# A change to a kernel

A Trainium2 kernel in raw Bass. Each change is traced through the code before it is run; then its result is given, and at the end why.

## The inputs

From the reference program:

~~~python
kernel_name = 'mk_rec_standalone_d1_rec_r8_6bdfae'
_drawn_inputs = setup_inputs
def setup_inputs(seed: int=0):
    np.random.seed(seed)
    _w = jnp.asarray
    def _rec_inputs():
        import jax
        import jax.numpy as jnp
        _rk = jax.random.key(seed)
        r_M = -0.00340659 + 1.00146 * jax.random.normal(jax.random.fold_in(_rk, 1), (512, 512), jnp.float32)
        r_mask = jax.random.bernoulli(jax.random.fold_in(_rk, 2), 0.8999, (1, 512, 6250))
        return (r_M, r_mask)
    r_M, r_mask = _rec_inputs()
    def _L0_rec_setup():
        import jax, jax.numpy as jnp
        import numpy as np
        HEADS = 8
        DIM_HEADS = 64
        LN_EPS = 1e-05
        def layer_norm(x):
            mu = jnp.mean(x, axis=-1, keepdims=True)
            var = jnp.var(x, axis=-1, keepdims=True)
            return (x - mu) / jnp.sqrt(var + LN_EPS)
        key = jax.random.key(seed)
        ks = jax.random.split(key, 12)
        e, n, M_dim, d = (256, 6250, 512, 256)
        inner = HEADS * DIM_HEADS
        s = lambda fan: 1.0 / np.sqrt(fan)
        return {'M': jax.random.normal(ks[0], (e, M_dim), jnp.float32), 'x': jax.random.normal(ks[1], (n, d), jnp.float32), 'mask': jax.random.bernoulli(ks[2], 0.9, (1, e, n)), 'Wq': jax.random.normal(ks[3], (inner, M_dim), jnp.float32) * s(M_dim), 'Wkv': jax.random.normal(ks[4], (2 * inner, d), jnp.float32) * s(d), 'bkv': jax.random.normal(ks[5], (2 * inner,), jnp.float32) * 0.01, 'Wo': jax.random.normal(ks[6], (M_dim, inner), jnp.float32) * s(inner), 'bo': jax.random.normal(ks[7], (M_dim,), jnp.float32) * 0.01, 'W1': jax.random.normal(ks[8], (4 * M_dim, M_dim), jnp.float32) * s(M_dim), 'b1': jax.random.normal(ks[9], (4 * M_dim,), jnp.float32) * 0.01, 'W2': jax.random.normal(ks[10], (M_dim, 4 * M_dim), jnp.float32) * s(4 * M_dim), 'b2': jax.random.normal(ks[11], (M_dim,), jnp.float32) * 0.01}
    _L0_rec_all = _L0_rec_setup()
    _L0_rec_in = {k: v for k, v in _L0_rec_all.items() if k in ('x', 'Wq', 'Wkv', 'bkv', 'Wo', 'bo', 'W1', 'b1', 'W2', 'b2')}
    del _L0_rec_all
    return {'r_M': r_M, 'r_mask': r_mask, 'L0_rec_x': _L0_rec_in['x'], 'L0_rec_Wq': _L0_rec_in['Wq'], 'L0_rec_Wkv': _L0_rec_in['Wkv'], 'L0_rec_bkv': _L0_rec_in['bkv'], 'L0_rec_Wo': _L0_rec_in['Wo'], 'L0_rec_bo': _L0_rec_in['bo'], 'L0_rec_W1': _L0_rec_in['W1'], 'L0_rec_b1': _L0_rec_in['b1'], 'L0_rec_W2': _L0_rec_in['W2'], 'L0_rec_b2': _L0_rec_in['b2']}
def setup_inputs(seed=0):
    import zlib
    import numpy as np
    out = dict(_drawn_inputs(seed))
    spreads = {}
    factors = {'L0_rec_bkv': 5.271, 'L0_rec_bo': 5.614, 'L0_rec_b1': 8.0, 'L0_rec_b2': 6.723}
    for name, (base, spread) in spreads.items():
        noise = np.random.default_rng([zlib.crc32(name.encode()), seed]).standard_normal(out[name].shape)
        drawn = base * np.exp(spread * noise) if base else spread * noise
        out[name] = jnp.asarray(drawn.astype(out[name].dtype))
    for name, factor in factors.items():
        out[name] = (out[name] * factor).astype(out[name].dtype)
    return out
~~~

## The kernel

This version passes the check below. Parts that the changes do not touch are left out, as marked.

~~~python
import math
from contextlib import ExitStack
import concourse.bass as bass
from concourse import mybir
from concourse.alu_op_type import AluOpType as ALU
ACT = mybir.ActivationFunctionType
F32 = mybir.dt.float32
F32R = mybir.dt.float32r
BF16 = mybir.dt.bfloat16
U8 = mybir.dt.uint8
P = 128
E = 512
N = 6250
D = 256
DM = 512
INNER = 512
HEADS = 8
DH = 64
FF = 2048
QT = E // P
PAIRS = HEADS // 2
U = 2 * QT
KT = 7
CHUNK = KT * P
CHUNKS = -(-N // CHUNK)
NPAD = CHUNKS * CHUNK
HALF = CHUNK // 2
# ... lines 28 to 30 left out
MC = DM // P
BIG = 2.0 ** 100
EPS = 1e-5
SCALE = DH ** -0.5
TERMS = ((0, 0), (0, 1), (1, 0))
RING = 3
TWICE = 3
KEYS_RING = 1
QUAD = 4
# ... lines 40 to 61 stand in the diff
     'S E0 E1 Z K H L X B1',
     'S U3 E0 E1 U4 X M0 Q',
     'S U5 E0 E1 U6 X B0'),
    ('S U7 V0 E0 V1 E1 X M1',
     'S E0 E1 Z K H L X B1',
     'S V2 E0 V3 E1 X M0',
     'S E0 V4 E1 X B0'),
)
def chunk_schedule(first, last):
# ... lines 71 to 77 stand in the diff
                    step = (kind, p, t)
                elif kind == "E":
                    step = (kind, p, (t, i))
                elif kind == "X":
                    step = (kind, p, t - 1) if t else (kind, p - 1, QT - 1)
                elif kind == "V":
                    step = (kind, 0, i)
                elif kind == "N":
                    if last:
                        continue
                    step = ("V", 1, i)
                elif kind == "U":
# ... lines 90 to 95 stand in the diff
                    step = (kind, p + 1, i)
                elif kind in "MB":
                    step = (kind, p - i, i)
                elif kind == "Z":
                    step = (kind, p - 1, i)
# ... lines 101 to 119 stand in the diff
        def sb(name, shape, dt, where=ctx):
            return where.enter_context(nc.sbuf_tensor(name, shape, dt))
        def psum(name, shape):
            return ctx.enter_context(nc.psum_tensor(name, shape, F32))
        def sem(name):
            return ctx.enter_context(nc.semaphore(name))
        slot = psum("slot", [P, RING, 2, 512])
        tail = psum("tail", [P, 2, 512])
        tp, outT = tail[:, 0], tail[:, 1]
        ident = sb("ident", [P, P], F32)
        q2 = [sb("q2_hi", [P, PAIRS, E], F32R), sb("q2_lo", [P, PAIRS, E], F32R)]
        acc = sb("acc", [P, PAIRS, QT, P], F32)
        bk_sb = sb("bk_sb", [P, PAIRS], F32)
        bv_sb = sb("bv_sb", [P, PAIRS], F32)
# ... lines 134 to 139 left out
        total = sb("total", [P, PAIRS, U], F32)
        inv = sb("inv", [P, PAIRS, U], F32)
# ... lines 142 to 151 left out
        val = sb("val", [P, KT + TWICE, INNER], F32, att)
        outT_sb = sb("outT_sb", [P, E], F32, att)
        late = att.enter_context(ExitStack())
        x_late = sb("x_late", [P, DC, HALF], F32, late)
        late.close()
        prob = sb("prob", [P, 2, 2, CHUNK], F32, att)
        st = sb("st", [P, 2, QUAD, 2 * KT, 2 * LANES], F32, att)
        moved = att.enter_context(ExitStack())
        pt = sb("pt", [P, 4, QUAD, 2 * KT, 2 * LANES], F32, moved)
# ... lines 161 to 176 left out
        at, start = {}, 0
# ... lines 178 to 181 left out
        def late(name, shape, dt):
            taken[0] += 4 * math.prod(shape[1:])
            return sb(name, shape, dt)
        def up_to(place):
# ... lines 186 to 201 stand in the diff
        stats = late("stats", [P, QT, 6], F32)
        meanvar = late("meanvar", [P, QT, 2], F32)
        var_eps = late("var_eps", [P, QT], F32)
        rstd = late("rstd", [P, QT], F32)
        shift = late("shift", [P, QT], F32)
        up_to("st0")
        hid = late("hid", [P, 2, E], F32)
        hid2 = [late("hid_hi", [P, 2, E], F32R), late("hid_lo", [P, 2, E], F32R)]
# ... lines 210 to 218 left out
        x_in, mask_in, bk_in, bias_in = sem("x_in"), sem("mask_in"), sem("bk_in"), sem("bias_in")
        wo_in, mres_in = sem("wo_in"), sem("mres_in")
        w1_in, w2_in = [sem("w1_in0"), sem("w1_in1")], [sem("w2_in0"), sem("w2_in1")]
        out_done = sem("out_done")
        zeroed, ident_ready = sem("zeroed"), sem("ident_ready")
# ... lines 224 to 226 left out
        filled = [sem(f"filled{j}") for j in range(RING)]
        drained = [sem(f"drained{j}") for j in range(RING)]
        q_filled, q_copied = sem("q_filled"), sem("q_copied")
        qhi_done, qlo_done, khi_done = sem("qhi_done"), sem("qlo_done"), sem("khi_done")
        k0_hi, klo_done = sem("k0_hi"), sem("klo_done")
        lower_ready = sem("lower_ready")
        exp_done = sem("exp_done")
        xposed = sem("xposed")
        landed = [sem(f"landed{b}") for b in range(4)]
        v_filled, v_copied = sem("v_filled"), sem("v_copied")
        f_filled, acc_added = sem("f_filled"), sem("acc_added")
        pv_done = sem("pv_done")
        outT_copied = sem("outT_copied")
# ... lines 240 to 247 stand in the diff
        w1hi, w1lo, w2hi, w2lo = sem("w1hi_s"), sem("w1lo_s"), sem("w2hi_s"), sem("w2lo_s")
        hid_filled, hidhi, hid_f32, hidlo = sem("hid_filled"), sem("hidhi_s"), sem("hid_f32"), sem("hidlo_s")
        shift_ready, var_kept = sem("shift_ready"), sem("var_kept")
        var_ready, rstd_ready = sem("var_ready"), sem("rstd_ready")
        invT_filled, invT_copied, half_done, half_scaled = sem("invT_filled"), sem("invT_copied"), sem("half_done"), sem("half_scaled")
        down_done, z_ready = sem("down_done"), sem("z_ready")
        def in_register(eng, value):
            return value if isinstance(value, int) else eng.to_reg(value)
# ... lines 256 to 259 left out
        def val_at(kt, parity):
            return kt if kt < TWICE and parity else TWICE + kt
# ... lines 262 to 266 left out
        def pair_no(c, p):
            return c * PAIRS + p
        def is_past(n, bound):
            return not isinstance(n, int) or n >= bound
        def unit_use(c, p, t, h):
            at = 2 * t + h + (1 if t >= 2 else 0)
            before = 3 * pair_no(c, p) + at // RING + (1 if at % RING == 0 else 0)
            if isinstance(c, int) and c == CHUNKS - 1 and p == PAIRS - 1 and t >= 2 and at % RING == KEYS_RING:
                before -= 1
            return at % RING, before
        def keys_use(n):
# ... lines 278 to 283 stand in the diff
            for c in range(CHUNKS):
                body(c, chunk_schedule(c == 0, c == CHUNKS - 1), c % 2)
        def hidden_tiles(eng, body):
# ... lines 287 to 299 left out
        def per_head(stat, p):
            v = stat[:, p, :].rearrange("p (h t) -> p t h", h=2)
            return v.unsqueeze(3).to_broadcast([P, QT, 2, DH])
        def head(p, h):
            start = P * (p % PAIRS) + DH * h
            return slice(start, start + DH)
        def m_bank(t):
# ... lines 307 to 319 stand in the diff
            return kst[part][:, p % 2, b * HALF:b * HALF + HALF]
        block = ctx.enter_context(nc.Block())
        @block.sync
        def _(sp):
            sp.dma_start(wk_raw0[:], wk[:, :, :P]).then_inc(wk_in[0], 16)
            for b in range(2):
                cols = slice(b * HALF, b * HALF + HALF)
                sp.dma_start((x_raw, x_late)[b][:], x[0, :, :, cols]).then_inc(x0_in[b], 16)
# ... lines 328 to 336 left out
            sp.dma_start(bv_sb[:], bv).then_inc(bias_in, 16)
            sp.dma_start(b1_sb[:], b1).then_inc(bias_in, 16)
            def body(c, sched, parity):
                for kind, p, i in sched:
# ... lines 341 to 347 stand in the diff
                        if isinstance(n, int) and n < 2:
                            sp.wait_ge(q_filled, PAIRS if n else 1)
# ... lines 350 to 356 stand in the diff
                                             st[LANES * a:LANES * a + LANES, i, b]).then_inc(landed[buf], 16)
                    if kind == "R":
                        taken = in_register(sp, x_taken(c) + i)
# ... lines 360 to 362 left out
                        src = x[c + 1] if isinstance(c, int) else x[bass.ds(c + 1, 1)].rearrange("a p k n -> (a p) k n")
                        sp.dma_start(x_raw[:], src[:, :, i * HALF:i * HALF + HALF]).then_inc(x_in, 16)
                    if kind == "Q":
                        lowered = in_register(sp, (c + 1) * QT)
                        sp.wait_ge(zeroed, 2)
                        sp.wait_ge(lower_ready, lowered)
                        src = mask[c + 1] if isinstance(c, int) else mask[bass.ds(c + 1, 1)].rearrange("a p k n -> (a p) k n")
                        sp.dma_start(mask_raw[:], src).then_inc(mask_in, 16)
# ... lines 371 to 389 stand in the diff
                    for taken in (w1hi, w1lo, w2hi, w2lo):
                        sp.wait_ge(taken, i - 1 + j)
                    sp.dma_start(w1_raw[:, j], w1[bass.ds(i + j, 1)].rearrange("a p k n -> (a p) k n")).then_inc(w1_in[j], 16)
# ... lines 393 to 398 left out
        def _(pool):
            nc.gpsimd.memset(ident[:], 0.0).then_inc(zeroed, 1)
# ... lines 401 to 416 left out
            def body(c, sched, parity):
                final = isinstance(c, int) and c == CHUNKS - 1
# ... lines 419 to 421 left out
                for kind, p, i in sched:
# ... lines 423 to 454 left out
                    if kind == "J":
                        half = slice(i * HALF, i * HALF + HALF)
                        read, made = in_register(pool, keys_use(pair_no(c, PAIRS - 1)) + 1), in_register(pool, KT * (c + 1))
# ... lines 458 to 466 left out
                    if kind == "S" and p == PAIRS - 1 and not final:
                        j, before = unit_use(c, p, i, 1)
# ... lines 469 to 472 left out
                        pool.wait_ge(drained[j], read)
                        lower_tile(i)
                    if kind == "O" and i == 0:
                        pool.wait_ge(wo_in, 16)
                        pool.wait_ge(v_filled, KT * CHUNKS)
                        nc.gpsimd.tensor_copy(wo2[0][:], wo_raw[:]).then_inc(wohi, 1)
# ... lines 479 to 490 stand in the diff
                pool.wait_ge(var_ready, before + t + 1)
                nc.gpsimd.tensor_scalar(var_eps[:, t:t + 1], meanvar[:, t, 1:2], EPS, None, ALU.add).then_inc(var_kept, 1)
                pool.wait_ge(var_kept, before + t + 1)
                nc.gpsimd.tensor_tensor(rstd[:, t:t + 1], var_eps[:, t:t + 1], minus_half[:], ALU.pow).then_inc(rstd_ready, 1)
                pool.wait_ge(rstd_ready, before + t + 1)
                nc.gpsimd.tensor_scalar(shift[:, t:t + 1], meanvar[:, t, 0:1], rstd[:, t:t + 1], -1.0, ALU.mult, ALU.mult).then_inc(shift_ready, 1)
            chunks(pool, body)
            def hidden_lo(i, j):
                pool.wait_ge(hidhi, i + j + 1)
                nc.gpsimd.tensor_tensor(hid_split(i + j, j, 1), hid[:, j], hid_split(i + j, j, 0), ALU.subtract).then_inc(hidlo, 1)
# ... lines 501 to 504 left out
        def _(act):
# ... lines 506 to 510 left out
            for b in range(2):
                cols = slice(b * HALF, b * HALF + HALF)
# ... lines 513 to 529 left out
            def body(c, sched, parity):
                for kind, p, i in sched:
# ... lines 532 to 539 left out
                    if kind == "V":
                        own = c + p
# ... lines 542 to 547 left out
                    if kind == "U" and i % 2 == 1:
                        own = i // 2
# ... lines 550 to 556 left out
                    if kind == "H":
                        act.wait_ge(filled[KEYS_RING], keys_use(n) + 1)
                        if is_past(n, 2):
                            act.wait_ge(klo_done, n - 1)
                        nc.scalar.activation(k_raw[:].rearrange("p (b n) -> p b n", b=2), slot[:, KEYS_RING, :, :HALF],
                                             ACT.Identity, bias=bk_sb[:, p % PAIRS:p % PAIRS + 1]).then_inc(drained[KEYS_RING], 1)
                    if kind == "C":
                        act.wait_ge(pv_done, KT * (n + 1))
                        if isinstance(n, int) and n == 0:
                            act.wait_ge(qlo_done, PAIRS)
                        if is_past(n, 1):
# ... lines 568 to 580 stand in the diff
                            act.wait_ge(wk_lo, 2)
                        if isinstance(n, int) and n < 2:
                            act.wait_ge(q_filled, PAIRS if n else 1)
# ... lines 584 to 590 stand in the diff
                                              st[LANES * a:LANES * a + LANES, i, b]).then_inc(landed[buf], 16)
                    if kind == "Z":
# ... lines 593 to 604 stand in the diff
                        down_weights_hi(0, 0)
                    if kind == "s":
                        layer_scale(p, 0, m_ready)
                    if kind == "m":
                        act.wait_ge(mT_filled, p + 1)
                        nc.scalar.copy(mT2[0][:, :, P * p:P * p + P], m_bank(p)).then_inc(mThi, 1)
            def up_weights_hi(n, j):
                act.wait_ge(w1_in[j], (n - j) * 8 + 16)
                nc.scalar.copy(w12[0][:, j], w1_raw[:, j]).then_inc(w1hi, 1)
# ... lines 614 to 636 left out
        def _(dve):
# ... lines 638 to 643 left out
            for b in range(2):
                cols = slice(b * HALF, b * HALF + HALF)
# ... lines 646 to 657 left out
            nc.vector.scalar_tensor_tensor(out=q2[1][:, 0], in0=first_q, scalar=-SCALE, in1=q2[0][:, 0],
                                           op0=ALU.mult, op1=ALU.subtract).then_inc(qlo_done, 1)
            dve.wait_ge(wq_hi, 2)
            nc.vector.tensor_tensor(wq2[1][:], wq_raw[:], wq2[0][:], ALU.subtract).then_inc(wq_lo, 1)
            dve.wait_ge(zeroed, 2)
            def body(c, sched, parity):
                final = isinstance(c, int) and c == CHUNKS - 1
                for kind, p, i in sched:
                    n = pair_no(c, p)
                    if kind == "S":
                        masks = taken = None
                        if p == 0 and (i == 0 or not final):
# ... lines 670 to 681 stand in the diff
                            if h == 0 and taken is not None:
                                dve.wait_ge(stats_kept, taken)
                            dve.wait_ge(filled[j], written)
                            nc.vector.tensor_tensor_reduce(
                                out=prob[:, i % 2, h].rearrange("p (b n) -> p b n", b=2),
                                in0=slot[:, j, :, :HALF], in1=lower[:, i].rearrange("p (b n) -> p b n", b=2),
                                scale=1.0, scalar=negmax_old[:, p, u:u + 1], op0=ALU.add, op1=ALU.min,
                                accum_out=negmax[:, p, u:u + 1]).then_inc(drained[j], 1)
                    if kind == "X":
# ... lines 691 to 741 stand in the diff
                        down_weights_lo(0, 0)
                    if kind == "m":
# ... lines 744 to 754 stand in the diff
                nc.vector.tensor_tensor(w12[1][:, j], w1_raw[:, j], w12[0][:, j], ALU.subtract).then_inc(w1lo, 1)
            def down_weights_lo(n, j):
                dve.wait_ge(w2hi, n + 1)
                nc.vector.tensor_tensor(w2_split(n, j, 1), w2_raw[:, j], w2_split(n, j, 0), ALU.subtract).then_inc(w2lo, 1)
# ... lines 759 to 766 left out
                    down_weights_lo(n + 1, 1 - j)
            hidden_tiles(dve, hidden_hi)
# ... lines 769 to 775 stand in the diff
                for n, (a, b, k) in enumerate(terms):
                    last = nc.tensor.matmul(dst, stationary(a, k), moving(b, k), start=(n == 0), stop=(n == len(terms) - 1))
                return last
            def split(width):
                return [(a, b, k) for a, b in TERMS for k in range(width)]
            def keys_half(p, j, b):
                return products(slot[:, j, b, :HALF], lambda a, k: wk2[a][:, k, P * p:P * p + P],
                                lambda m, k: x2[m][:, k, b * HALF:b * HALF + HALF], split(DC))
# ... lines 784 to 806 left out
            def bank_plan(c, sched):
                plan, last = {}, None
                for step in sched:
                    if step[0] in "VF" and not v_in_outT(c, step[1], step[2]):
                        plan[step], last = last, step
                return plan
            def tp_free(c, before):
                if before is None and isinstance(c, int) and c == 0:
                    pe.wait_ge(q_copied, 2)
                    return
                if before is None:
                    pe.wait_ge(v_copied, KT * c + 1)
                elif before[0] == "V":
# ... lines 820 to 825 stand in the diff
                banks = bank_plan(c, sched)
                for step in sched:
                    kind, p, i = step
                    n = pair_no(c, p)
                    if kind == "S":
                        if isinstance(c, int) and c == 0 and i == 0:
                            pe.wait_ge(qlo_done, p + 1)
                        if i == 0 and is_past(n, 1):
# ... lines 834 to 846 left out
                    if kind == "U":
                        own, half = i // 2, i % 2
# ... lines 849 to 859 left out
                    if kind == "V":
# ... lines 861 to 869 left out
                        products(outT if v_in_outT(c, p, i) else tp, lambda a, k: x2[a][:, k, P * i:P * i + P], lambda m, k: wv2[m][:, k],
                                 split(DC)).then_inc(v_filled, 1)
                    if kind == "K":
                        pe.wait_ge(drained[KEYS_RING], keys_use(n))
# ... lines 874 to 878 left out
                        for b in range(2):
                            if p == PAIRS and b == 1:
                                pe.wait_ge(xlo_ready, x_taken(c + 1))
# ... lines 882 to 892 stand in the diff
                            pe.wait_ge(v_copied, KT * c + i + 1)
                        first_buf = move_buf(p, 0)
# ... lines 895 to 926 stand in the diff
                        pe.wait_ge(m_ready, p + 1)
                        if p == 3:
                            pe.wait_ge(mTlo, 1)
                        for k in range(MC):
                            last = nc.tensor.transpose(m_bank(p)[:, k], norm[:, p, P * k:P * k + P], ident[:])
# ... lines 932 to 941 left out
                    if kind == "F":
                        if isinstance(n, int) and n == 0:
                            pe.wait_ge(ident_ready, 1)
                        tp_free(c, banks[step])
                        pe.wait_ge(outT_copied, n + 1)
# ... lines 947 to 963 stand in the diff
                        if p == 0:
                            project(i, 0, 2)
                        elif p == 1:
# ... lines 967 to 1048 left out
~~~

## The check

Each version is built for the chip and then run in the instruction-level simulator with its race detector on. The run must end, and the outputs must be finite and agree with the reference within bounds. A version can fail by a data race, a semaphore race, a deadlock, NaN or inf, wrong values, a read of memory that it has not written, or a refusal by the build. The simulator fills memory that was never written with NaN and refuses most reads of bytes that still belong to an earlier tile. The race detector takes semaphore waits and drains, with what follows from them, as order. Queue order serves between TensorE's matmuls and transposes, except in the row-tile case below; on another engine it does not order a compute instruction's write after an earlier compute instruction's read, whatever the distance. It also counts as data races, when nothing orders them, two engines on one PSUM bank and 32-partition quadrant, reads included; two matmuls from different row tiles of one tiling mode into one bank and quadrant; and two Pool instructions in which different Q7 cores both read or both write the same 16 partitions, the cores being counted from each operand's start partition. A wait on an engine's compute instruction covers its earlier compute instructions. Most reads of SBUF or PSUM bytes last written under another tensor's name are refused, padding included.

## Change 1, to the kernel above

~~~diff
--- before.py
+++ after.py
@@ -40,22 +40,32 @@
 LANES = P // QUAD
 PAIR_LANDED = 16 * QUAD * QUAD
 ROUNDS = (
-    ('S E0 E1 W0 W1 W2 W3 X M1 R0',
+    ('S E0 E1 W0 W1 W2 W3 X M1 R0 I0',
      'S E0 V1 E1 Z K H L X B1',
      'S E0 E1 F W4 W5 W6 C A X M0 Q',
      'S E0 E1 V2 X B0'),
     ('S E0 E1 W0 W1 W2 W3 X M1',
      'S E0 V3 E1 Z K H L X B1',
      'S E0 E1 F W4 W5 W6 C A X M0',
-     'S E0 E1 V4 X B0 I0'),
+     'S E0 E1 V4 X B0 I1'),
     ('S E0 V5 E1 W0 W1 X M1',
      'S E0 V6 E1 Z K H J0 L X B1',
-     'S E0 E1 F W2 W3 W4 A X R1 I1 M0',
+     'S E0 E1 F W2 W3 W4 A X R1 M0',
      'S E0 E1 W5 W6 C X B0 J1'),
     ('S E0 E1 W0 W1 W2 W3 X M1',
-     'S E0 E1 Z F K H L A X B1 O0',
-     'S E0 E1 W4 W5 W6 C X M0 O1',
+     'S E0 E1 Z F K H L A X B1',
+     'S E0 E1 W4 W5 W6 C X M0',
      'S E0 E1 N0 X B0'),
+)
+LAST = (
+    ('S E0 V5 E1 W0 W1 X M1',
+     'S E0 V6 E1 Z K H L X B1',
+     'S E0 E1 F W2 W3 W4 A i0 X I2 M0',
+     'S E0 E1 W5 v0 W6 d0 X D0 B0'),
+    ('S E0 E1 W0 W1 W2 W3 i0 X M1',
+     'S E0 E1 Z v0 W4 W5 W6 d0 X D0 B1 O0',
+     'S E0 E1 w0 i1 X M0',
+     'S E0 E1 w1 v1 X B0'),
 )
 FIRST = (
     ('S U2 E0 E1 X M1 R0',
@@ -71,7 +81,8 @@
     out = []
     for p in range(PAIRS):
         for t in range(QT):
-            for word in (FIRST if first and p < len(FIRST) else ROUNDS)[p][t].split():
+            table = FIRST if first and p < len(FIRST) else LAST if last and p >= PAIRS - len(LAST) else ROUNDS
+            for word in table[p % len(table)][t].split():
                 kind, i = word[0], int(word[1:] or 0)
                 step = (kind, p, i)
                 if kind == "S":
@@ -90,6 +101,10 @@
                     step = (kind, 0, i)
                 elif kind in "WC":
                     step = (kind, p - 2, i)
+                elif kind == "w":
+                    step = (kind, p - 1, i)
+                elif kind in "ivdD":
+                    step = (kind, p - 2 + i, (0, 1))
                 elif kind in "FA":
                     step = (kind, p - 3, i)
                 elif kind in "KHL":
@@ -101,19 +116,15 @@
                 if first and step[1] < 0 or last and (kind in "JRQ" or step[1] == PAIRS) or not last and kind in "IO":
                     continue
                 out.append(step)
-                if kind == "A" and last and step[1] >= 0:
-                    out.append(("N", step[1], 0))
     if last:
         a, b = PAIRS - 2, PAIRS - 1
-        first, second = (("W", a, kt) for kt in range(KT)), (("X", b, 3), ("M", b, 1), ("B", b, 1), ("Z", b, 0), ("I", b, 2))
-        out.extend([("F", 1, 0), ("A", 1, 0), ("N", 1, 0), ("i", a, 0), ("P", a, (0, 1)), *first, *second])
-        out.extend([("G", 0, 0), ("T", 0, 0), ("G", 1, 0), ("T", 1, 0), ("v", a, 0), ("D", 0, 0), ("D", 1, 0), ("d", a, (0, 1))])
-        out.extend([("Y", 0, 0), ("Y", 0, 1), ("i", b, 0), ("v", b, 0), ("P", b, (0,)), ("w", b, 0), ("d", b, (0,))])
-        out.extend([("Y", 1, 0), ("Y", 1, 1), ("c", 0, 0), ("c", 1, 0), ("c", 2, 0), ("Y", 2, 0), ("Y", 2, 1), ("P", b, (1,)), ("w", b, 1)])
-        out.extend([("l", 0, 0), ("s", 0, 0), ("l", 1, 0), ("e", 0, 0), ("d", b, (1,)), ("s", 1, 0), ("m", 0, 0)])
-        out.extend([("Y", 0, 2), ("Y", 0, 3), ("m", 1, 0), ("e", 1, 0), ("Y", 1, 2), ("Y", 1, 3), ("Y", 2, 2), ("Y", 2, 3), ("e", 2, 0)])
-        out.extend([("u", 0, 0), ("u", 1, 0), ("l", 2, 0), ("s", 2, 0), ("l", 3, 0), ("s", 3, 0), ("r", 0, 0), ("r", 1, 0)])
-        out.extend([("m", 2, 0), ("m", 3, 0), ("u", 0, 1), ("u", 1, 1), ("r", 2, 0), ("r", 3, 0)])
+        out.extend([("X", b, 3), ("M", b, 1), ("d", a, (0, 1)), ("B", b, 1), ("D", a, (0, 1)), ("Z", b, 0), ("O", b, 1), ("I", b, 3)])
+        out.extend([*(("Y", 0, t) for t in range(QT)), ("i", b, 0), ("v", b, 0), ("w", b, 0), ("d", b, (0,)), ("D", b, (0,))])
+        out.extend([*(("Y", 1, t) for t in range(QT)), ("c", 0, 0), ("c", 1, 0), ("c", 2, 0), ("Y", 2, 0), ("Y", 2, 1), ("w", b, 1)])
+        out.extend([("l", 0, 0), ("s", 0, 0), ("l", 1, 0), ("d", b, (1,)), ("s", 1, 0), ("D", b, (1,)), ("e", 0, 0), ("m", 0, 0)])
+        out.extend([("m", 1, 0), ("Y", 2, 2), ("Y", 2, 3), ("l", 2, 0), ("s", 2, 0), ("e", 1, 0), ("l", 3, 0), ("s", 3, 0), ("e", 2, 0)])
+        out.extend([("u", 0, 0), ("u", 1, 0), ("r", 0, 0), ("r", 1, 0), ("m", 2, 0), ("m", 3, 0), ("u", 0, 1), ("u", 1, 1)])
+        out.extend([("r", 2, 0), ("r", 3, 0)])
     return out
 def build(nc, x, mask, mt, mn, wq, wk, wv, bk, bv, wo, bo, w1, b1, w2, b2, out):
     with ExitStack() as ctx:
@@ -186,16 +197,18 @@
             if at[place] > taken[0]:
                 sb(f"kept_{place}", [P, at[place] - taken[0]], U8)
             taken[0] = at[place]
-        wo_raw = late("wo_raw", [P, PAIRS, DM], F32)
-        wo2 = [late("wo_hi", [P, PAIRS, DM], F32R), late("wo_lo", [P, PAIRS, DM], F32R)]
+        with ExitStack() as same:
+            wo_raw = sb("wo_raw", [P, PAIRS, DM], F32, same)
+        wo_lo = late("wo_lo", [P, PAIRS, DM], F32R)
+        ao2 = [late("ao_hi", [P, PAIRS, E], F32R), late("ao_lo", [P, PAIRS, E], F32R)]
+        wo2 = [late("wo_hi", [P, PAIRS, DM], F32R), wo_lo]
         w1_raw = late("w1_raw", [P, 2, MC, P], F32)
         w2_raw = late("w2_raw", [P, 2, DM], F32)
-        ao2 = [late("ao_hi", [P, PAIRS, E], F32R), late("ao_lo", [P, PAIRS, E], F32R)]
-        invT_sb = late("invT_sb", [P, 2, E], F32)
+        b2_sb = late("b2_sb", [P, DM], F32)
         up_to("x_raw")
         m_res = late("m_res", [P, QT, DM], F32)
+        invT_sb = late("invT_sb", [P, E], F32)
         bo_sb = late("bo_sb", [P, DM], F32)
-        b2_sb = late("b2_sb", [P, DM], F32)
         up_to("prob")
         w12 = [late("w1_hi", [P, 2, MC, P], F32R), late("w1_lo", [P, 2, MC, P], F32R)]
         w2_hi = late("w2_hi", [P, 2, DM], F32R)
@@ -240,8 +253,8 @@
         acc_scaled = sem("acc_scaled")
         drop_ready, alpha_ready = sem("drop_ready"), sem("alpha_ready")
         total_scaled, stats_kept = sem("total_scaled"), sem("stats_kept")
-        inv_ready, norm_ready = sem("inv_ready"), sem("norm_ready")
-        aoT_filled, aohi, aolo = sem("aoT_filled"), sem("aohi_s"), sem("aolo_s")
+        inv_ready, stayed = sem("inv_ready"), sem("stayed")
+        aohi, aolo = sem("aohi_s"), sem("aolo_s")
         wohi, wolo, mres_ready = sem("wohi_s"), sem("wolo_s"), sem("mres_ready")
         proj_done, m_ready, ln_step, mres2 = sem("proj_done"), sem("m_ready"), sem("ln_step"), sem("mres2")
         mT_filled, mThi, mTlo = sem("mT_filled"), sem("mThi_s"), sem("mTlo_s")
@@ -278,6 +291,12 @@
             return 3 * (n - 1) + 1
         def move_buf(p, g):
             return 2 * (p % 2) + g
+        def moved_in_place(c, p):
+            return c == CHUNKS - 1 and p == PAIRS - 1
+        def turns(c, p):
+            return ((1, 2), (3,)) if moved_in_place(c, p) else ((0, 1, 2), (3,))
+        def landed_by(c, p):
+            return PAIR_LANDED * moves(c, p) - (16 * QUAD if moved_in_place(c, p) else 0)
         def moves(c, p):
             return 2 * c + p // 2 + 1
         def chunks(eng, body):
@@ -307,13 +326,17 @@
             bank = (outT, slot[:, 2, 1], tp, outT)[t]
             return bank.rearrange("p (k n) -> p k n", k=MC)
         def out_bank(p):
-            return outT if p == PAIRS - 2 else tp
+            return tp if p == PAIRS - 1 else outT
+        def row_bank(p):
+            return slot[:, 2, 0] if p == PAIRS - 1 else tp
         def halves_of(parts):
             return slice(parts[0] * E // 2, (parts[-1] + 1) * E // 2)
         def by_quadrant(t, order):
             return t.rearrange(f"p ({order}) -> p a t i", a=QUAD, t=2, i=LANES)
-        def gather_bank(p):
-            return slot[:, 2, p % 2]
+        def splits(p, parts):
+            return p + parts[0] + 1
+        def scaled(p, parts):
+            return 2 * p + parts[-1] + 1
         def by_head(t):
             return t.rearrange("p t (h d) -> p t h d", h=2)
         def key_half(p, b, part):
@@ -341,7 +364,7 @@
                     if kind == "M":
                         n, buf = pair_no(c, p), move_buf(p, i)
                         read = in_register(sp, KT * (n - 1)) if is_past(n, 2) else None
-                        written = in_register(sp, QT * n + 2 * i + 2)
+                        written = in_register(sp, 2 * (QT * n + 2 * i + 2))
                         sp.wait_ge(wv_lo, 1)
                         if isinstance(n, int) and n == 0:
                             sp.wait_ge(wk_lo, 2)
@@ -350,7 +373,7 @@
                         if read is not None:
                             sp.wait_ge(pv_done, read)
                         sp.wait_ge(xposed, written)
-                        for turn in (0, 1, 2):
+                        for turn in turns(c, p)[0]:
                             for a in (0, 2, 1, 3):
                                 b = (a + turn) % QUAD
                                 sp.dma_start(pt[LANES * b:LANES * b + LANES, buf, a],
@@ -371,19 +394,22 @@
                     if kind == "I" and i == 0:
                         sp.wait_ge(xlo_ready, 2 * CHUNKS)
                         sp.wait_ge(lower_ready, CHUNKS * QT)
+                        sp.dma_start(m_res[:, :QT - 1], mn[:, :QT - 1]).then_inc(mres_in, 16)
+                    if kind == "I" and i == 1:
                         sp.wait_ge(pv_done, KT * PAIRS * (CHUNKS - 1))
-                        sp.dma_start(m_res[:], mn).then_inc(mres_in, 16)
-                        sp.dma_start(bo_sb[:], bo.to_broadcast([P, DM])).then_inc(bias_in, 16)
-                        sp.dma_start(b2_sb[:], b2.to_broadcast([P, DM])).then_inc(bias_in, 16)
-                    if kind == "I" and i == 1:
+                        sp.dma_start(m_res[:, QT - 1:], mn[:, QT - 1:]).then_inc(mres_in, 16)
+                        sp.dma_start(bo_sb[:], bo.to_broadcast([P, DM])).then_inc(mres_in, 16)
+                    if kind == "I" and i == 2:
                         sp.wait_ge(filled[KEYS_RING], keys_use(pair_no(c, PAIRS - 1)) + 1)
                         sp.dma_start(wo_raw[:], wo).then_inc(wo_in, 16)
-                    if kind == "I" and i == 2:
-                        sp.wait_ge(v_filled, KT * CHUNKS)
+                    if kind == "I" and i == 3:
                         sp.wait_ge(klo_done, PAIRS * CHUNKS - 1)
+                        for j, used in unit_use(c, p, QT - 1, 0), unit_use(c, p, QT - 1, 1):
+                            sp.wait_ge(filled[j], used + 1)
                         for j in range(2):
                             sp.dma_start(w1_raw[:, j], w1[j]).then_inc(w1_in[j], 16)
                             sp.dma_start(w2_raw[:, j], w2[j]).then_inc(w2_in[j], 16)
+                        sp.dma_start(b2_sb[:], b2.to_broadcast([P, DM])).then_inc(bias_in, 16)
             chunks(sp, body)
             with sp.Fori(2, FT - 1, 2) as i:
                 for j in range(2):
@@ -479,12 +505,20 @@
                         pool.wait_ge(wohi, 1)
                         nc.gpsimd.tensor_tensor(wo2[1][:], wo_raw[:], wo2[0][:], ALU.subtract).then_inc(wolo, 1)
                     if kind == "O" and i == 1:
-                        pool.wait_ge(mres_in, 16)
-                        pool.wait_ge(bias_in, 16 * 4)
+                        pool.wait_ge(mres_in, 16 * 3)
                         nc.gpsimd.tensor_tensor(m_res[:], m_res[:], bo_sb[:].unsqueeze(1).to_broadcast([P, QT, DM]), ALU.add).then_inc(mres_ready, 1)
+                    if kind == "M" and moved_in_place(c, p):
+                        n = pair_no(c, p)
+                        pool.wait_ge(pv_done, KT * (n - 1))
+                        pool.wait_ge(xposed, 2 * (QT * n + 2 * i + 2))
+                        for a in range(QUAD):
+                            own = slice(LANES * a, LANES * a + LANES)
+                            nc.gpsimd.tensor_copy(pt[own, move_buf(p, i), a], st[own, i, a]).then_inc(stayed, 1)
+                            pool.wait_ge(stayed, QUAD * i + a + 1)
                     if kind == "l":
                         inv_deviation(p, 0)
                     if kind == "r":
+                        pool.wait_ge(bias_in, 16 * 3)
                         pool.wait_ge(m_ready, p + 1)
                         nc.gpsimd.tensor_tensor(m_res[:, p], norm[:, p], b2_sb[:], ALU.add).then_inc(mres2, 1)
             def inv_deviation(t, before):
@@ -568,13 +602,10 @@
                             act.wait_ge(f_filled, n)
                         nc.scalar.copy(outT_sb[:].rearrange("p (g t a i) -> p g a t i", g=2, a=QUAD, t=2),
                                        outT.rearrange("p (g a t i) -> p g a t i", g=2, a=QUAD, t=2)).then_inc(outT_copied, 1)
-                    if kind == "T":
-                        act.wait_ge(aoT_filled, p + 1)
-                        nc.scalar.activation(ao2[0][:, p], gather_bank(p), ACT.Identity, bias=bv_sb[:, p:p + 1]).then_inc(aohi, 1)
                     if kind == "B":
                         buf = move_buf(p, i)
                         read = in_register(act, KT * (n - 1)) if is_past(n, 2) else None
-                        written = in_register(act, QT * n + 2 * i + 2)
+                        written = in_register(act, 2 * (QT * n + 2 * i + 2))
                         act.wait_ge(zeroed, 2)
                         if isinstance(n, int) and n == 0:
                             act.wait_ge(wv_lo, 1)
@@ -584,7 +615,7 @@
                         if read is not None:
                             act.wait_ge(pv_done, read)
                         act.wait_ge(xposed, written)
-                        for turn in (3,):
+                        for turn in turns(c, p)[1]:
                             for a in (0, 2, 1, 3):
                                 b = (a + turn) % QUAD
                                 act.dma_start(pt[LANES * b:LANES * b + LANES, buf, a],
@@ -593,12 +624,14 @@
                         act.wait_ge(drop_ready, n + 1)
                         nc.scalar.activation(alpha[:, p % PAIRS], drop[:, p % PAIRS], ACT.Exp).then_inc(alpha_ready, 1)
                     if kind == "v":
-                        act.wait_ge(invT_filled, p - PAIRS + 3)
-                        nc.scalar.copy(invT_sb[:, p % 2], gather_bank(p)).then_inc(invT_copied, 1)
+                        act.wait_ge(invT_filled, p + 1)
+                        if p > 0:
+                            act.wait_ge(half_scaled, 2 * p)
+                        nc.scalar.copy(invT_sb[:], row_bank(p)).then_inc(invT_copied, 1)
                     if kind == "d":
-                        cols, made = halves_of(i), p + i[0] + 1
-                        act.wait_ge(half_scaled, made - 1)
-                        nc.scalar.activation(ao2[0][:, p, cols], outT_sb[:, cols], ACT.Identity, bias=bv_sb[:, p:p + 1]).then_inc(aohi, 1)
+                        act.wait_ge(half_scaled, scaled(p, i))
+                        nc.scalar.activation(ao2[0][:, p, halves_of(i)], outT_sb[:, halves_of(i)], ACT.Identity,
+                                             bias=bv_sb[:, p:p + 1]).then_inc(aohi, 1)
                     if kind == "c" and p < 2:
                         up_weights_hi(p, p)
                     if kind == "c" and p == 2:
@@ -670,12 +703,12 @@
                             masks = in_register(dve, CHUNKS * QT + 1 if final else c * QT + i + 1)
                         if i == 0 and is_past(n, PAIRS):
                             taken = in_register(dve, 2 * (n - PAIRS + 1))
-                        free = in_register(dve, QT * n + i - 1) if is_past(QT * n + i, 2) else None
                         for h in range(2):
                             j, before = unit_use(c, p, i, h)
                             written, u = in_register(dve, before + 1), QT * h + i
+                            free = in_register(dve, 2 * (QT * n + i - 2) + h + 1) if is_past(QT * n + i, 2) else None
                             dve.wait_ge(zeroed, 2)
-                            if h == 0 and free is not None:
+                            if free is not None:
                                 dve.wait_ge(xposed, free)
                             if h == 0 and masks is not None:
                                 dve.wait_ge(lower_ready, masks)
@@ -691,51 +724,44 @@
                         g, t2 = i // 2, i % 2
                         if t2 == 0 and is_past(n, 1):
                             dve.wait_ge(landed[move_buf(p - 1, g)], PAIR_LANDED * moves(c, p - 1))
-                        dve.wait_ge(exp_done, U * n + 2 * i + 2)
-                        nc.vector.transpose(
-                            st[:, g].rearrange("p b k (t i) -> p k b t i", t=2)[:, :, :, t2],
-                            prob[:, i % 2].rearrange("p h (k b i) -> p (h k) b i", b=QUAD, i=LANES)).then_inc(xposed, 1)
+                        for h in range(2):
+                            dve.wait_ge(exp_done, U * n + 2 * i + h + 1)
+                            nc.vector.transpose(
+                                st[:, g].rearrange("p b (h k) (t i) -> p h k b t i", h=2, t=2)[:, h, :, :, t2],
+                                prob[:, i % 2, h].rearrange("p (k b i) -> p k b i", b=QUAD, i=LANES)).then_inc(xposed, 1)
                     if kind == "A":
                         dve.wait_ge(acc_scaled, n + 1)
                         dve.wait_ge(f_filled, n + 1)
                         own = acc[:, p % PAIRS].rearrange("p t n -> p (t n)")
                         nc.vector.tensor_tensor(own, own, tp, ALU.add).then_inc(acc_added, 1)
-                    if kind == "N":
-                        dve.wait_ge(stats_kept, 2 * (n + 1))
-                        nc.vector.reciprocal(inv[:, p], total[:, p]).then_inc(inv_ready, 1)
-                        dve.wait_ge(acc_added, n + 1)
-                        dve.wait_ge(inv_ready, p + 1)
-                        nc.vector.tensor_tensor(by_head(acc[:, p]), by_head(acc[:, p]), per_head(inv, p), ALU.mult).then_inc(norm_ready, 1)
-                    if kind == "D":
-                        dve.wait_ge(aohi, p + 1)
-                        nc.vector.scalar_tensor_tensor(out=ao2[1][:, p], in0=gather_bank(p), scalar=bv_sb[:, p:p + 1], in1=ao2[0][:, p],
-                                                       op0=ALU.add, op1=ALU.subtract).then_inc(aolo, 1)
                     if kind == "i":
                         dve.wait_ge(stats_kept, 2 * (n + 1))
                         nc.vector.reciprocal(inv[:, p], total[:, p]).then_inc(inv_ready, 1)
                     if kind == "d":
-                        cols, made = halves_of(i), p + i[0] + 1
-                        dve.wait_ge(invT_copied, p - PAIRS + 3)
-                        if p == PAIRS - 2:
+                        dve.wait_ge(invT_copied, p + 1)
+                        if p >= PAIRS - 2:
+                            dve.wait_ge(half_done, 2 * (p - PAIRS + 2) + i[-1] + 1)
+                        else:
                             dve.wait_ge(pv_done, KT * (n + 1))
-                        else:
-                            dve.wait_ge(half_done, i[0] + 1)
-                        if made > 3:
-                            dve.wait_ge(aolo, made - 1)
+                        if p > 0:
+                            dve.wait_ge(aohi, splits(p, i) - 1)
+                            dve.wait_ge(aolo, splits(p, i) - 1)
                         for g in i:
                             own = halves_of((g,))
                             nc.vector.tensor_tensor(by_quadrant(outT_sb[:, own], "t a i"), by_quadrant(out_bank(p)[:, own], "a t i"),
-                                                    by_quadrant(invT_sb[:, p % 2, own], "t a i"), ALU.mult).then_inc(half_scaled, 1)
-                        dve.wait_ge(half_scaled, made - 1)
-                        dve.wait_ge(aohi, made)
-                        nc.vector.scalar_tensor_tensor(out=ao2[1][:, p, cols], in0=outT_sb[:, cols], scalar=bv_sb[:, p:p + 1],
-                                                       in1=ao2[0][:, p, cols], op0=ALU.add, op1=ALU.subtract).then_inc(aolo, 1)
+                                                    by_quadrant(invT_sb[:, own], "t a i"), ALU.mult).then_inc(half_scaled, 1)
+                    if kind == "D":
+                        dve.wait_ge(half_scaled, scaled(p, i))
+                        dve.wait_ge(aohi, splits(p, i))
+                        own = halves_of(i)
+                        nc.vector.scalar_tensor_tensor(out=ao2[1][:, p, own], in0=outT_sb[:, own], scalar=bv_sb[:, p:p + 1],
+                                                       in1=ao2[0][:, p, own], op0=ALU.add, op1=ALU.subtract).then_inc(aolo, 1)
                     if kind == "l":
                         if p == 0:
                             dve.wait_ge(mres_ready, 1)
-                            dve.wait_ge(xposed, QT * PAIRS * CHUNKS)
+                            dve.wait_ge(xposed, 2 * QT * PAIRS * CHUNKS)
                         dve.wait_ge(proj_done, p + 1)
-                        layer_norm(p, slot[:, p // 2, p % 2], 2 * p)
+                        layer_norm(p, slot[:, p // 2, p % 2], 0)
                     if kind == "e" and p < 2:
                         up_weights_lo(p, p)
                     if kind == "e" and p == 2:
@@ -744,11 +770,11 @@
                         dve.wait_ge(mThi, p + 1)
                         nc.vector.tensor_tensor(mT2[1][:, :, P * p:P * p + P], m_bank(p), mT2[0][:, :, P * p:P * p + P],
                                                 ALU.subtract).then_inc(mTlo, 1)
-            def layer_norm(t, src, count):
+            def layer_norm(t, src, before):
                 nc.vector.tensor_tensor(norm[:, t], src, m_res[:, t], ALU.add).then_inc(ln_step, 1)
-                dve.wait_ge(ln_step, count + 1)
+                dve.wait_ge(ln_step, 2 * (before + t) + 1)
                 nc.vector.bn_stats(stats[:, t], norm[:, t]).then_inc(ln_step, 1)
-                dve.wait_ge(ln_step, count + 2)
+                dve.wait_ge(ln_step, 2 * (before + t) + 2)
                 nc.vector.bn_aggr(meanvar[:, t], stats[:, t]).then_inc(var_ready, 1)
             def up_weights_lo(n, j):
                 dve.wait_ge(w1hi, n + 1)
@@ -769,7 +795,7 @@
             dve.wait_ge(mres2, QT)
             for t in range(QT):
                 dve.wait_ge(down_done, FT - 2 + t)
-                layer_norm(t, slot[:, t // 2, t % 2], 2 * (QT + t))
+                layer_norm(t, slot[:, t // 2, t % 2], QT)
         @block.tensor
         def _(pe):
             def products(dst, stationary, moving, terms):
@@ -820,6 +846,16 @@
                     pe.wait_ge(v_copied, KT * (c + before[1]) + before[2] + 1)
                 else:
                     pe.wait_ge(acc_added, pair_no(c, before[1]) + 1)
+            def ring_free(c):
+                emptied = dict(unit_use(c, PAIRS - 1, t, h) for t in range(QT) for h in range(2))
+                for j in range(RING):
+                    pe.wait_ge(drained[j], emptied[j] + 1)
+            def accumulator(p, n, tiles):
+                pe.wait_ge(acc_scaled, n + 1)
+                for t in tiles:
+                    columns = by_quadrant(out_bank(p)[:, halves_of((t // 2,))], "a t i")
+                    nc.tensor.matmul(columns[:, :, t % 2], acc[:, p, t], ident[:].rearrange("p (a i) -> p a i", a=QUAD),
+                                     start=(t == tiles[0]), stop=False)
             by_moving = sorted(split(MC), key=lambda term: term[1])
             def body(c, sched, parity):
                 final = c == CHUNKS - 1
@@ -882,11 +918,16 @@
                             last = keys_half(p % PAIRS, KEYS_RING, b)
                         last.then_inc(filled[KEYS_RING], 1)
                     if kind == "W":
+                        summed = final and p >= 0
                         if i == 0:
-                            if is_past(n, 1):
+                            if summed and p > 0:
+                                pe.wait_ge(half_scaled, 2 * p)
+                            elif is_past(n, 1):
                                 pe.wait_ge(outT_copied, n)
                             else:
                                 pe.wait_ge(v_copied, 4)
+                            if summed:
+                                accumulator(p, n, range(QT))
                             for g in range(2):
                                 pe.wait_ge(landed[move_buf(p, g)], PAIR_LANDED * moves(c, p))
                         if p == 0:
@@ -895,32 +936,35 @@
                         for h in range(2):
                             moving = pt[:, first_buf:first_buf + 2, :, KT * h + i, :]
                             last = nc.tensor.matmul(outT[DH * h:DH * h + DH], val[:, val_at(i, parity ^ (p < 0)), head(p, h)], moving,
-                                                    start=(i == 0 and not (final and p == PAIRS - 2)), stop=(i == KT - 1))
+                                                    start=(i == 0 and not summed), stop=(i == KT - 1))
                         last.then_inc(pv_done, 1)
                     if kind == "w":
-                        pe.wait_ge(landed[move_buf(p, i)], PAIR_LANDED * moves(c, p))
+                        if p == PAIRS - 1:
+                            pe.wait_ge(invT_copied, PAIRS - 1)
+                        else:
+                            pe.wait_ge(half_scaled, 2 * p)
+                        accumulator(p, n, (2 * i, 2 * i + 1))
+                        pe.wait_ge(landed[move_buf(p, i)], landed_by(c, p))
+                        if moved_in_place(c, p):
+                            pe.wait_ge(stayed, QUAD * (i + 1))
                         for kt in range(KT):
                             for h in range(2):
-                                last = nc.tensor.matmul(tp[DH * h:DH * h + DH, halves_of((i,))], val[:, val_at(kt, parity), head(p, h)],
+                                last = nc.tensor.matmul(out_bank(p)[DH * h:DH * h + DH, halves_of((i,))], val[:, val_at(kt, parity), head(p, h)],
                                                         pt[:, move_buf(p, i), :, KT * h + kt, :], start=False, stop=(kt == KT - 1))
                         last.then_inc(half_done, 1)
-                    if kind == "P":
-                        pe.wait_ge(acc_scaled, n + 1)
-                        if p == PAIRS - 2:
-                            pe.wait_ge(outT_copied, n)
-                        else:
-                            pe.wait_ge(acc_added, n - 1)
-                        for t in range(2 * i[0], 2 * i[-1] + 2):
-                            columns = by_quadrant(out_bank(p)[:, halves_of((t // 2,))], "a t i")
-                            nc.tensor.matmul(columns[:, :, t % 2], acc[:, p, t], ident[:].rearrange("p (a i) -> p a i", a=QUAD),
-                                             start=(t == 2 * i[0]), stop=False)
                     if kind == "v":
                         pe.wait_ge(inv_ready, p + 1)
-                        pe.wait_ge(aolo, p - 1)
+                        if p == PAIRS - 1:
+                            ring_free(c)
+                        elif p > 0:
+                            pe.wait_ge(invT_copied, p)
+                        else:
+                            pe.wait_ge(ident_ready, 1)
+                            pe.wait_ge(acc_added, n)
                         for h in range(2):
                             for t in range(QT):
                                 u = QT * h + t
-                                last = nc.tensor.matmul(gather_bank(p)[DH * h:DH * h + DH, P * t:P * t + P],
+                                last = nc.tensor.matmul(row_bank(p)[DH * h:DH * h + DH, P * t:P * t + P],
                                                         inv[:, p, u:u + 1].to_broadcast([P, DH]), ident[:], start=True, stop=True)
                         last.then_inc(invT_filled, 1)
                     if kind == "m":
@@ -947,17 +991,9 @@
                         for t in range(QT):
                             last = nc.tensor.transpose(tp[:, P * t:P * t + P], outT_sb[:, P * t:P * t + P], ident[:])
                         last.then_inc(f_filled, 1)
-                    if kind == "G":
-                        pe.wait_ge(norm_ready, p + 1)
-                        if p == 0:
-                            emptied = dict(unit_use(c, PAIRS - 1, t, h) for t in range(QT) for h in range(2))
-                            for j in range(RING):
-                                pe.wait_ge(drained[j], emptied[j] + 1)
-                        for t in range(QT):
-                            last = nc.tensor.transpose(gather_bank(p)[:, P * t:P * t + P], acc[:, p, t], ident[:])
-                        last.then_inc(aoT_filled, 1)
                     if kind == "Y":
                         if p == 0 and i == 0:
+                            ring_free(c)
                             pe.wait_ge(wohi, 1)
                             pe.wait_ge(wolo, 1)
                         pe.wait_ge(aolo, p + 2 + (1 if p == 2 and i >= 2 else 0))
~~~

### Trace

1. Hunks in order.
 - Tables: `LAST` serves p=2,3 of chunk 6; I0/I1 earlier; new kinds i, v, d, D, w; the tail is rebuilt.
 - Late tensors: `wo_raw` shares bytes with `wo_lo`; `ao2`, `wo_hi`, `w1_raw`, `w2_raw`, `b2_sb`, `invT_sb` move, and `invT_sb` halves.
 - Semaphores: `stayed` in; `norm_ready`, `aoT_filled` out.
 - Helpers `turns`, `landed_by`, `splits`, `scaled`, `out_bank`, `row_bank`.
 - SP: `xposed` counts double; diagonal DMAs dropped for the last pair; I0..I3 split.
 - Pool: O1 and r waits; M copies the diagonal.
 - ACT: T goes; v and d are recounted.
 - DVE: X split by h; N and old D go; d and D separate; `layer_norm` counts.
 - PE: `ring_free`, `accumulator`; W, w, v changed; P and G go.

2. Schedule. p=2 takes `LAST[0]`, p=3 takes `LAST[1]`, since `p % 2` is 0 and 1. W runs pair 0 during p=2 and pair 1 during p=3. w gives (2,0), (2,1), then the tail (3,0), (3,1). Pairs 0 and 1 get no C, F or A; F and A still run for pair -1 at p=2.

3. X by halves. The view `"p b (h k) (t i) -> p h k b t i"`, then `[:, h, :, :, t2]`, is [p,7,4,32]; `prob[:, i % 2, h]` splits 896 into 7*4*32. Each tile now adds 2 to `xposed`. M and B ask `2 * (QT * n + 2 * i + 2)`. S asks `2 * (QT * n + i - 2) + h + 1`: first at tile 2, 1 and 2; a middle tile T asks for half h of T-2. The l wait is 2*4*4*7=224, the full total. The counts agree.

4. Is `outT` free for pair 0? W0 has n=24 and waits `outT_copied` 24, reached by C of pair -1 at p=1. The accumulator waits `acc_scaled` 25. Its first matmul covers 128 partitions with start, so the bank's bits clear; the Trainium skill's PSUM page says later writes without that flag overwrite where the bit is clear and add where it is set. The other three tiles name other columns and overwrite, then W adds with start false. V6 falls between W1 and W2, but the placement predicate `v_in_outT` is left out; the regular third round has V6 between the same W steps of an open group, so a V there in `outT` would spoil every chunk.

5. The d chain. d(0) waits `invT_copied` 1 and `pv_done` 175, then adds 2 to `half_scaled`. ACT d waits `scaled`=2 and makes `aohi` 1; D makes `aolo` 1. d(1) asks `aohi` and `aolo` 1 and reaches 4; d(2) asks 2 and reaches 6; d(3,(0,)) asks 3 and reaches 7; d(3,(1,)) asks 4 and reaches 8. `outT_sb` is thus rewritten only after both readers. Its earlier reader, F(-1), is covered by A's `f_filled` 24. For `invT_sb`, ACT v waits `half_scaled` 0, 2, 4, 6.

6. Banks. W0 of pair 1 waits `half_scaled` 2; w(2,0) waits 4. v(0) writes `tp` after `acc_added` 24; v(1) and v(2) wait `invT_copied` 1 and 2; v(3) uses slot 2 after `ring_free`. Could w(3,1) write `tp` while DVE d(3,(0,)) reads it? w(3,1) waits only `invT_copied` 3 and data, but PE first passes Y(2,0), which waits `aolo` 4. That is D(3,(0,)), after `half_scaled` 7. The bank is quiet. The second start in w(3,1) clears bits, not data, and half 0 is complete. m(0) on `outT` and m(2) on `tp` follow `m_ready`, after the DVE reads.

7. Diagonal copy. SP drops turn 0, where b=a: four DMAs per buffer, 64 counts; `landed_by` subtracts 16*4 from 256*14. Pool copies `st[own, i, a]` to `pt[own, ..., a]`, the same blocks, SBUF to SBUF. It waits `pv_done` 7*26=182, and W gives exactly 182. `xposed` covers both tiles of the move. Each of eight copies is followed by a `stayed` wait, 1 to 8; w asks 4 and 8. Reads and writes are chained to PE.

8. Deadlock. SP M(2,0) waits `pv_done` 175 from W6 in the next round; that needs W's `landed` for pair 0, moved earlier. DVE d(0) at p=2 t3 needs PE v(0) and W6 from that round, and PE's W0 of pair 1 comes a round later. d(1) needs v(1), fed by i(1) at p=3 t0. i(2) needs the statistics of Z(2), a round earlier. w(2,1) needs B(2,1) at p=3 t1, behind ACT d(1), which needs W6(1) and v(1). No cycle appears.

9. Aliases. `wo_raw` and `wo_lo` are both 4*512*4=8192 bytes at one address; Pool makes `wo_hi`, waits `wohi`, then subtracts elementwise in place, and nobody reads `wo_raw` afterwards. `ao_hi` and `ao_lo` occupy bytes 8 to 24 KiB, formerly `wo_hi` and `wo_lo`. Those were guarded by the last keys and `v_filled` 49; d follows W6(0), later on PE than K and V6, and PE completes matmuls in order. `wo_hi` moves to 24 to 32 KiB, formerly `w1_raw` and `w2_raw`, whose guard included `klo_done` 27.

10. Does Pool's O0 have that guard? Its printed waits are `wo_in`, `v_filled` and `wohi`. Z(2) precedes it; the Pool lines for Z are left out, but acc scaling consumes `alpha`, and ACT's alpha for pair 2 comes after E of p=3. Those exps follow S of pair 3, whose matmuls need the split keys. The chain covers it, resting partly on unprinted lines.

11. `w1_raw`, `w2_raw` and `b2_sb` move to 32 to 42 KiB and I3 waits `klo_done` plus the last two units' `filled`: slot 1 and slot 2. That orders all PE reads up to S(3,3). If bytes lay there that DVE reads without PE having waited for it, `filled` would not suffice; the owning declarations are left out. Old `ao2` there was written only after all S.

12. After x_raw the total stays 8192+2048+2048. `invT_sb` sits where `bo_sb` began; v(0) is behind W of pair -1 on PE, the `pv_done` 168 condition. I0 writes three rows, 6144 bytes, waiting only the x and mask readers; the fourth row waits 168. `mres_in` totals 48, and `bias_in` at r totals 48.

13. Nothing printed fails. `layer_norm` counts equal the old ones. The riskiest access is the second-half accumulation into `tp` beside the DVE read, closed by Y(2,0)'s `pe.wait_ge(aolo, ...)`. The remaining doubt is aliasing against undisclosed tensors. The forecast is a pass.

Verdict before the run: it passes the check (chance of passing: 77 in 100).

### Result

The version passed the check.

## Why change 1 passed

A near version failed with a data race:

~~~text
RaceCondition: Serialization hazard (Pool instruction with Q7 core 2 reading SBUF partitions 32-47 then Pool instruction with Q7 core 0 reading SBUF partitions 32-47): the earlier instruction is Pool instruction #263 and engine Pool is only synchronized with Pool instructions through #262 when the current instruction issues; two Q7 cores both reading, or both writing, the same 16 SBUF partitions at the same time can corrupt data and hang the Pool engine (seen on trn2 hardware). Make the Pool engine wait for the earlier instruction's completion before it issues the current one.
Earlier instruction:
[cut]
~~~

From that version to this one:

~~~diff
--- before.py
+++ after.py
@@ -515,4 +515,5 @@
                             own = slice(LANES * a, LANES * a + LANES)
                             nc.gpsimd.tensor_copy(pt[own, move_buf(p, i), a], st[own, i, a]).then_inc(stayed, 1)
+                            pool.wait_ge(stayed, QUAD * i + a + 1)
                     if kind == "l":
                         inv_deviation(p, 0)
~~~

The pass rests most narrowly on the new Pool loop that copies `st[own, i, a]` to `pt[own, move_buf(p, i), a]` on 32 partitions per trip. By the settled rule, which the message shows, Q7 cores count from an operand's start partition. An instruction starting at partition 0 reads 32-47 with core 2; the `a = 1` copy, starting at 32, reads them with core 0.

The copies among themselves are disjoint, so neighbouring trips do not meet. The danger is a full-width Pool instruction before or after the loop. The message names #263 as reading 32-47 with core 2, which the `a = 0` copy on 0-31 cannot be. Likely it is O0's `wo2[1]` subtraction: the wait on `wohi` just before it would be the synchronization through #262. The message as cut does not name it.

`pool.wait_ge(stayed, QUAD * i + a + 1)` settles both sides. After `a = 0` it waits for 1 or 5, and the check lets a wait cover earlier instructions of that engine, so the full-width one is finished before `a = 1`. After `a = 3` it waits for 4 or 8 before later full-width work, such as O1. The near version lacks only this line.

The trace in hindsight. The forecast was right. Step 7 decided it: it recorded that each of the eight copies is followed by a `stayed` wait, 1 to 8, but tested only data and counts, never which Q7 cores read which partitions. The wait's need was therefore missed.

Recounted and confirmed: 224, 175, 182, 168, 27, 48, 6144 and the `half_scaled` chain to 8.

Steps 4, 10 and 11 rested partly on left-out lines: the V placement predicate, Pool's Z lines and the owners of the reused bytes. The pass settles these for the simulator, the aliasing doubt of step 13 among them; a chip was not run.

To carry over. When a change adds Pool instructions that start at partitions 32, 64 or 96 among full-width ones, map the Q7 cores from each operand's start partition and find a completion wait or an explicit drain between instructions whose different cores read, or write, the same 16 partitions.
